# A change to a kernel

A Trainium2 kernel in Tile for eight cores. Each change is traced through the code before it is run; then its result is given, and at the end why.

## The inputs

From the reference program:

~~~python
kernel_name = 'mk_flamingo_gated_d1_seqx_r8_d09cfa'
~~~

The reference program's inputs, by name, type and shape, before any split over the cores:

~~~text
x: bfloat16 [8, 56, 512]
ctx_4096: bfloat16 [8, 1500, 512]
mask_BxSxS2_ff0: bfloat16 [8, 56, 1500]
g_xattn: bfloat16 [1]
g_ffn: bfloat16 [1]
L0_xattn_wq: bfloat16 [512, 4096]
L0_xattn_wk: bfloat16 [512, 1024]
L0_xattn_wv: bfloat16 [512, 1024]
L0_xattn_wo: bfloat16 [4096, 512]
L0_ffn_A: bfloat16 [4, 16, 512]
L0_ffn_B: bfloat16 [4, 512, 16]
L0_ffn_Wr: bfloat16 [4, 512]
~~~

## The kernel

This version passes the check below.

~~~python
import numpy as np
import ml_dtypes
import concourse.bass as bass
import concourse.tile as tile
from concourse import mybir
from concourse.libnrt import PhysicalAddress, get_dma_mask_from_physical, logical_to_physical_core_id
BF = mybir.dt.bfloat16
F32 = mybir.dt.float32
AF = mybir.ActivationFunctionType
OP = mybir.AluOpType
ET = mybir.EngineType
S = 56
SK = 1500
NT = 12
D = 512
HKV = 8
G = 4
R = G * S
EPS = 1e-5
LIM = 1e20
SCALE = 1.0 / float(np.sqrt(np.float32(128.0)))
PIECE = [(0, 256), (256, 256), (512, 512), (1024, SK - 1024)]
LATE = 4
BIG = 1e30
SPAN = [(0, 512), (512, 512), (1024, SK - 1024)]
def input_shard_spec():
    b = ("core_a", "core_b", "hbm")
    return {
        "x": (b, None, None),
        "ctx_4096": (b, None, None),
        "mask_BxSxS2_ff0": (b, None, None),
    }
def _rope_tables():
    inv = 1.0 / 10000.0 ** (np.arange(0, 128, 2, dtype=np.float32) / 128.0)
    ang = np.arange(SK, dtype=np.float32)[None, :] * inv[:, None].astype(np.float32)
    c, s = np.cos(ang), np.sin(ang)
    cos = np.concatenate([c, c], 0)
    sin = np.concatenate([s, -s], 0)
    return cos.astype(ml_dtypes.bfloat16), sin.astype(ml_dtypes.bfloat16)
def kernel(tc, ins, outs):
    nc = tc.nc
    x, ctx, mask = ins["x"], ins["ctx_4096"], ins["mask_BxSxS2_ff0"]
    wq, wk, wv, wo = (ins["L0_xattn_" + n] for n in ("wq", "wk", "wv", "wo"))
    A, B, Wr = ins["L0_ffn_A"], ins["L0_ffn_B"], ins["L0_ffn_Wr"]
    out = outs[0]
    cos_np, sin_np = _rope_tables()
    cos_d = nc.inline_tensor(cos_np, name="cosT")
    sin_d = nc.inline_tensor(sin_np, name="sinT")
    idf_d = nc.inline_tensor(np.eye(128).astype(np.float32), name="identf")
    with (
        tc.sbuf_pool(name="const", bufs=1) as cp,
        tc.sbuf_pool(name="work", bufs=2) as wp,
        tc.sbuf_pool(name="small", bufs=1) as sp,
        tc.psum_pool(name="ps_proj", bufs=3) as pproj,
        tc.psum_pool(name="ps_s", bufs=2) as pss,
        tc.psum_pool(name="ps_o", bufs=1) as pso,
    ):
        ident = cp.tile([128, 128], BF, name="ident")
        identf = cp.tile([128, 128], F32, name="identf")
        xs = cp.tile([64, D], BF, name="xs")
        ctxT = cp.tile([128, 4, NT * 128 + 16], BF, name="ctxT")
        wk_s = cp.tile([128, 4, 1024], BF, name="wk_s")
        wv_s = cp.tile([128, 4, 1024], BF, name="wv_s")
        wq_s = cp.tile([128, 4, 4096], BF, name="wq_s")
        wo_s = [cp.tile([128, 16, D], BF, name="wo_s0"), cp.tile([128, 8, D], BF, name="wo_s1")]
        cosT = cp.tile([128, SK], BF, name="cosT_s")
        sinT = cp.tile([128, SK], BF, name="sinT_s")
        mask_s = cp.tile([2 * S, NT * 128], BF, name="mask_s")
        mT = cp.tile([128, NT, 64], BF, name="mT")
        emT = cp.tile([128, NT, S], BF, name="emT")
        aw = cp.tile([80, D + 256], BF, name="aw")
        aT = cp.tile([128, 6, 80], BF, name="aT")
        bn = cp.tile([128, 4, 128], BF, name="bn")
        gts = cp.tile([128, 2], BF, name="gts")
        KT = [cp.tile([128, NT * 128], BF, name=f"KT{h}") for h in range(HKV)]
        V = cp.tile([128, 4, NT, 256], BF, name="V")
        qT = [cp.tile([128, 2, R], BF, name=f"qT{p}") for p in range(4)]
        attnT = cp.tile([128, HKV, R], BF, name="attnT")
        xT = cp.tile([128, 4, 64], BF, name="xT")
        xn = cp.tile([64, D], BF, name="xn")
        x0T = cp.tile([128, 4, 64], BF, name="x0T")
        ones = cp.tile([128, 128], BF, name="ones")
        bones = cp.tile([128, 128], BF, name="bones")
        tg = cp.tile([128, 2], F32, name="tg")
        rt = cp.tile([128, 1], F32, name="rt")
        awT = cp.tile([128, 4, 74], F32, name="awT")
        Bt = cp.tile([128, 4, 128], BF, name="Bt")
        half = cp.tile([S, 1], F32, name="half")
        epst = cp.tile([S, 1], F32, name="epst")
        invd = cp.tile([128, 1], F32, name="invd")
        m8 = sp.tile([S, 20], F32, name="m8")
        invb = cp.tile([128, 1], BF, name="invb")
        rng = sp.tile([128, 17], F32, name="rng")
        okr = sp.tile([128, 17], F32, name="okr")
        okn = sp.tile([128, 1], F32, name="okn")
        okflag = sp.tile([1, 1], mybir.dt.int32, name="okflag")
        ctx_b = ctx[0]
        wk_r = wk[:, :].rearrange("(c p) n -> p c n", p=128)
        wv_r = wv[:, :].rearrange("(c p) n -> p c n", p=128)
        wq_r = wq[:, :].rearrange("(c p) n -> p c n", p=128)
        wo_r = wo[:, :].rearrange("(h p) n -> p h n", p=128)
        for a, n in PIECE:
            back = -n % 16
            assert back in (0, LATE)
            nc.sync.dma_start_transpose(ctxT[:, :, a : a + n + back], ctx_b[a - back : a + n, :])
        nc.scalar.dma_start(wk_s[:, :2, :256], wk_r[:, :2, :256])
        nc.scalar.dma_start(wk_s[:, 2:, :256], wk_r[:, 2:, :256])
        nc.scalar.dma_start(wv_s[:, :, :256], wv_r[:, :, :256])
        nc.gpsimd.memset(xs[32:64, :], 0.0)
        nc.gpsimd.memset(xn[32:64, :], 0.0)
        nc.gpsimd.memset(mask_s[32:64, :], 0.0)
        nc.gpsimd.memset(bn[:, :, 64:], 0.0)
        nc.gpsimd.memset(aw[64:, :D], 0.0)
        nc.gpsimd.memset(mask_s[:, SK:], -1e9)
        nc.sync.dma_start(xs[:S, :], x[0])
        nc.sync.dma_start(cosT[:], cos_d[:, :])
        nc.sync.dma_start(sinT[:], sin_d[:, :])
        nc.vector.memset(ones[:], 1.0)
        nc.vector.memset(ctxT[:, :, SK + LATE :], 0.0)
        nc.sync.dma_start(wq_s[:, :, :768], wq_r[:, :, :768])
        st = sp.tile([S, 6], F32, name="st")
        mv = sp.tile([S, 2], F32, name="mv")
        ve = sp.tile([S, 1], F32, name="ve")
        rs = sp.tile([S, 1], F32, name="rs")
        def norm_x():
            nc.vector.bn_stats(st[:], xs[:S, :])
            nc.vector.bn_aggr(mv[:], st[:])
            nc.vector.tensor_scalar(ve[:], mv[:, 1:2], EPS, None, op0=OP.add)
            nc.gpsimd.tensor_tensor(rs[:], ve[:], half[:], op=OP.pow)
            nc.vector.tensor_scalar(xn[:S, :], xs[:S, :], mv[:, 0:1], rs[:], op0=OP.subtract, op1=OP.mult)
            nc.sync.dma_start_transpose(xT[:], xn[:])
            load_rest()
        def load_rest():
            nc.sync.dma_start(wq_s[:, :, 768:1024], wq_r[:, :, 768:1024])
            nc.sync.dma_start(wk_s[:, :, 256:512], wk_r[:, :, 256:512])
            nc.sync.dma_start(mask_s[:S, :SK], mask[0])
            nc.sync.dma_start(wv_s[:, :, 256:], wv_r[:, :, 256:])
            nc.sync.dma_start(gts[:, 0:1], ins["g_xattn"][None, 0:1].to_broadcast([128, 1]))
            nc.sync.dma_start(gts[:, 1:2], ins["g_ffn"][None, 0:1].to_broadcast([128, 1]))
            nc.sync.dma_start_transpose(mT[:], mask_s[:64, :])
            nc.sync.dma_start(wk_s[:, :, 512:], wk_r[:, :, 512:])
            for p in range(1, 4):
                nc.sync.dma_start(wq_s[:, :, 1024 * p : 1024 * p + 1024], wq_r[:, :, 1024 * p : 1024 * p + 1024])
            nc.sync.dma_start(identf[:], idf_d[:, :])
            nc.sync.dma_start(aw[:64, :D], A[:, :, :].rearrange("e r f -> (e r) f"))
            nc.sync.dma_start(aw[64:68, :D], Wr[:, :])
            for e in range(4):
                nc.sync.dma_start(bn[:, :, 16 * e : 16 * e + 16], B[e].rearrange("(c p) r -> p c r", p=128))
            nc.sync.dma_start(mask_s[S:, :SK], mask[0])
            nc.sync.dma_start_transpose(x0T[:], xs[:])
            nc.sync.dma_start_transpose(Bt[:], bn[:].rearrange("p c r -> p (c r)"))
        def load_last():
            asum = sp.tile([80, 1], F32, name="asum")
            nc.vector.tensor_reduce(asum[:], aw[:, :D], axis=mybir.AxisListType.X, op=OP.add)
            nc.vector.tensor_scalar(asum[:], asum[:], 1.0 / D, None, op0=OP.mult)
            nc.vector.tensor_scalar(aw[:, D : D + 128], ones[:80, :], asum[:], None, op0=OP.mult)
            nc.vector.scalar_tensor_tensor(
                aw[:, D + 128 :], ones[:80, :], asum[:], aw[:, D : D + 128], op0=OP.mult, op1=OP.subtract
            )
            nc.sync.dma_start_transpose(aT[:], aw[:])
            nc.sync.dma_start(wo_s[0][:], wo_r[:, :16, :])
            nc.sync.dma_start(wo_s[1][:], wo_r[:, 16:24, :])
            wo_s.append(cp.tile([128, 8, D], BF, name="wo_s2"))
            nc.sync.dma_start(wo_s[2][:], wo_r[:, 24:32, :])
        def kproj(h, kraw, span, cs=(0, 1, 2, 3), pk=None):
            a, n = span
            o = a + (LATE if a >= 1024 else 0)
            if cs[0] == 0:
                pk = pproj.tile([128, 512], F32, name="pk", tag="pj")
            for c in cs:
                nc.tensor.matmul(
                    pk[:, :n], wk_s[:, c, 128 * h : 128 * h + 128], ctxT[:, c, o : o + n],
                    start=c == 0, stop=c == 3,
                )
            if cs[-1] == 3:
                nc.scalar.copy(kraw[:, a : a + n], pk[:, :n])
            return pk
        def krope_cos(h, kraw, a=0, n=SK):
            nc.gpsimd.tensor_tensor(KT[h][:, a : a + n], kraw[:, a : a + n], cosT[:, a : a + n], op=OP.mult)
        def krope_sin(t2, kraw, half_, a=0, n=SK):
            lo, hi = (0, 64) if half_ == 0 else (64, 0)
            nc.vector.tensor_tensor(
                t2[lo : lo + 64, a : a + n], kraw[hi : hi + 64, a : a + n], sinT[hi : hi + 64, a : a + n], op=OP.mult
            )
        def krope_add(h, t2, a=0, n=SK, eng=nc.vector):
            eng.tensor_tensor(KT[h][:, a : a + n], KT[h][:, a : a + n], t2[:, a : a + n], op=OP.add)
        def qproj(p):
            pq = pproj.tile([128, 2, R], F32, name="pq", tag="pj")
            for j in range(8):
                h = 8 * p + j
                for c in range(4):
                    nc.tensor.matmul(
                        pq[:, j // 4, S * (j % 4) : S * (j % 4) + S],
                        wq_s[:, c, 128 * h : 128 * h + 128], xT[:, c, :S],
                        start=c == 0, stop=c == 3,
                    )
            qr = wp.tile([128, 8, S], BF, name="qr", bufs=1)
            nc.scalar.copy(qr[:], pq[:].rearrange("p a (g s) -> p (a g) s", s=S))
            return qr
        def qrope(p, qr):
            t1 = wp.tile([128, 8, S], BF, name="qt1", bufs=1)
            t2 = wp.tile([128, 8, S], BF, name="qt2", bufs=1)
            cb = cosT[:, None, :S].to_broadcast([128, 8, S])
            nc.vector.tensor_tensor(t1[:], qr[:], cb, op=OP.mult)
            nc.vector.tensor_tensor(t2[0:64], qr[64:128], sinT[64:128, None, :S].to_broadcast([64, 8, S]), op=OP.mult)
            nc.vector.tensor_tensor(t2[64:128], qr[0:64], sinT[0:64, None, :S].to_broadcast([64, 8, S]), op=OP.mult)
            nc.vector.tensor_tensor(qT[p][:].rearrange("p a (g s) -> p (a g) s", s=S), t1[:], t2[:], op=OP.add)
        def vproj(p, t, mid=None):
            pv = pproj.tile([128, 2, 256], F32, name="pv", tag="pj")
            for j in range(2):
                o = 128 * (t + j) + (LATE if t >= 8 else 0)
                for c in range(4):
                    nc.tensor.matmul(
                        pv[:, j, :], ctxT[:, c, o : o + 128],
                        wv_s[:, c, 256 * p : 256 * p + 256], start=c == 0, stop=c == 3,
                    )
                if mid and j == 0:
                    mid()
            nc.scalar.copy(V[:, p, t : t + 2, :], pv[:])
        def scores(h, P, g):
            ps = pss.tile([128, 2, 512], F32, name="ps")
            for j in range(4):
                t = 4 * g + j
                nc.tensor.matmul(
                    ps[:, j // 2, R * (j % 2) : R * (j % 2) + R],
                    KT[h][:, 128 * t : 128 * t + 128], qT[h // 2][:, h % 2, :],
                    start=True, stop=True,
                )
            nc.scalar.activation(
                P[:, 4 * g : 4 * g + 4, :].rearrange("p (a b) r -> p a (b r)", b=2),
                ps[:, :, : 2 * R], AF.Exp, scale=SCALE,
            )
        def pmask(P, g):
            Pv = P[:, 4 * g : 4 * g + 4, :].rearrange("p t (g s) -> p t g s", s=S)
            nc.vector.tensor_tensor(
                Pv, Pv, emT[:, 4 * g : 4 * g + 4, None, :].to_broadcast([128, 4, G, S]), op=OP.mult
            )
        def psum_a(P, eng):
            a1 = wp.tile([128, 4, R], BF, name="a1")
            eng.tensor_tensor(a1[:], P[:, 0:4], P[:, 4:8], op=OP.add)
            return a1
        def psum_b(h, P, a1, tag="a2"):
            a2 = wp.tile([128, 4, R], BF, name="a2", tag=tag, bufs=2 if tag == "a1" else 1)
            nc.vector.tensor_tensor(a2[:], a1[:], P[:, 8:12], op=OP.add)
            a3 = wp.tile([128, 2, R], BF, name="a3", bufs=1)
            nc.vector.tensor_tensor(a3[:], a2[:, 0:2], a2[:, 2:4], op=OP.add)
            a4 = wp.tile([128, R], BF, name="a4")
            nc.vector.scalar_tensor_tensor(
                a4[:], a3[:, 0], 1.0, a3[:, 1], op0=OP.mult, op1=OP.add, accum_out=rng[:, 8 + h : 9 + h]
            )
            return a4
        def pv_mm(h, P, po, ts):
            for t in ts:
                nc.tensor.matmul(
                    po, V[:, h // 2, t, 128 * (h % 2) : 128 * (h % 2) + 128], P[:, t, :],
                    start=t == 0, stop=t == NT - 1,
                )
        def recip(h, a4, accum=True):
            pl = pproj.tile([128, R], F32, name="pl", tag="pj")
            nc.tensor.matmul(pl[:], ones[:], a4[:], start=True, stop=True)
            ln = wp.tile([128, R], F32, name="ln", bufs=1)
            nc.scalar.activation(ln[:], pl[:], AF.Ln)
            rc = wp.tile([128, R], F32, name="rc")
            if accum:
                nc.scalar.activation(rc[:], ln[:], AF.Exp, scale=-1.0, accum_out=rng[:, h : h + 1])
            else:
                nc.scalar.activation(rc[:], ln[:], AF.Exp, scale=-1.0)
            return rc
        def fold(h, a4, af):
            lo, hi = (0, 64) if h % 2 == 0 else (64, 0)
            sh = wp.tile([128, R], BF, name="sh", tag="a3", bufs=1)
            nc.vector.tensor_copy(sh[lo : lo + 64], a4[hi : hi + 64])
            nc.vector.tensor_tensor(af[lo : lo + 64], a4[lo : lo + 64], sh[lo : lo + 64], op=OP.add)
        def recip2(h, af):
            pl = pproj.tile([128, R], F32, name="pl", tag="pj")
            nc.tensor.matmul(pl[:], bones[:], af[:], start=True, stop=True)
            ln = wp.tile([128, R], F32, name="ln", bufs=1)
            nc.scalar.activation(ln[:], pl[:], AF.Ln)
            rc = [wp.tile([128, R], F32, name="rc") for _ in range(2)]
            nc.scalar.activation(rc[0][:], ln[:], AF.Exp, scale=-1.0, accum_out=rng[:, h : h + 1])
            return rc
        def spread(rc):
            nc.vector.tensor_copy(rc[1][64:128], rc[0][64:128])
            nc.vector.tensor_copy(rc[1][0:64], rc[0][64:128])
            nc.vector.tensor_copy(rc[0][64:128], rc[0][0:64])
        def norm(h, po, rc):
            nc.vector.scalar_tensor_tensor(
                attnT[:, h, :], po, tg[:, 0:1], rc[:], op0=OP.mult, op1=OP.mult
            )
        def wo_mm(pw, first, last, hfs=(0, 1)):
            for hf in hfs:
                for hd in range(first, last):
                    w, i = (0, hd) if hd < 16 else (hd // 8 - 1, hd % 8)
                    for oc in range(2):
                        a = 256 * hf + 128 * oc
                        nc.tensor.matmul(
                            pw[hf][:, oc, :], wo_s[w][:, i, a : a + 128],
                            attnT[:, hd // G, S * (hd % G) : S * (hd % G) + S],
                            start=hd == 0 and oc == 0, stop=hd == 31, skip_group_check=True,
                        )
        def warm2(n):
            pz2 = pss.tile([128, 512], F32, name="pz2", tag="ps")
            for _ in range(n):
                nc.tensor.matmul(pz2[:, :128], ones[:], ones[:], start=True, stop=True)
        def ffn(pw, check, y):
            x1T = sp.tile([128, 4, S], F32, name="x1T")
            x1q = sp.tile([128, 4, S], BF, name="x1q")
            for hf in range(2):
                c = slice(2 * hf, 2 * hf + 2)
                nc.vector.tensor_tensor(x1T[:, c, :], pw[hf][:], x0T[:, c, :S], op=OP.add)
                nc.scalar.activation(x1q[:, c, :], x1T[:, c, :], AF.Square)
            if check:
                nc.vector.tensor_scalar(okr[:], rng[:], LIM, 0.0, op0=OP.is_le, op1=OP.add, accum_out=okn[:])
            pf = pproj.tile([S, 10], F32, name="pf", tag="pj")
            for c in range(4):
                nc.tensor.matmul(pf[:], x1T[:, c, :], awT[:, c, 64:74], start=c == 0, stop=c == 3)
            psq = pproj.tile([S, 1], F32, name="psq", tag="pj")
            for c in range(4):
                nc.tensor.matmul(psq[:], x1q[:, c, :], invb[:], start=c == 0, stop=c == 3)
            pmid = pproj.tile([64, S], F32, name="pmid", tag="pj")
            for c in range(4):
                nc.tensor.matmul(pmid[:], awT[:, c, 0:64], x1T[:, c, :], start=c == 0, stop=c == 3)
            px1 = pso.tile([S, 512], F32, name="px1", tag="po")
            for c in range(4):
                nc.tensor.transpose(px1[:, 128 * c : 128 * c + 128], x1T[:, c, :], identf[:])
            if check:
                pok = pss.tile([1, 1], F32, name="pok", tag="ps")
                nc.tensor.matmul(pok[:], okn[:], invd[:], start=True, stop=True)
            nb = sp.tile([S, 1], F32, name="nb")
            nc.vector.scalar_tensor_tensor(nb[:], pf[:, 8:9], pf[:, 9:10], epst[:], op0=OP.mult, op1=OP.add)
            nc.vector.max(m8[:, 12:20], pf[:, 0:8])
            lnv = sp.tile([S, 1], F32, name="lnv")
            nc.scalar.activation(lnv[:], psq[:], AF.Ln, bias=nb[:])
            rstd = sp.tile([S, 1], F32, name="rstd")
            nc.scalar.activation(rstd[:], lnv[:], AF.Exp, scale=-0.5)
            lr = sp.tile([S, 8], F32, name="lr")
            nc.vector.match_replace(lr[:], m8[:, 0:16:2], pf[:, 0:8], BIG)
            dl = sp.tile([S, 4], F32, name="dl")
            nc.vector.tensor_scalar(dl[:], pf[:, 0:4], m8[:, 12:13], None, op0=OP.subtract)
            dk = sp.tile([S, 4], F32, name="dk")
            nc.vector.scalar_tensor_tensor(dk[:], lr[:, 0:4], BIG, dl[:], op0=OP.subtract, op1=OP.add)
            ek = sp.tile([S, 4, 16], BF, name="ek")
            es = sp.tile([S, 1], F32, name="es")
            nc.scalar.activation(ek[:], dk[:, :, None].to_broadcast([S, 4, 16]), AF.Exp, scale=rstd[:])
            x1 = sp.tile([S, D], F32, name="x1")
            nc.scalar.copy(x1[:], px1[:])
            mid = sp.tile([64, S], F32, name="mid")
            nc.vector.tensor_copy(mid[:], pmid[:])
            nc.vector.tensor_reduce(es[:], ek[:, :, 0], axis=mybir.AxisListType.X, op=OP.add)
            er = sp.tile([S, 1], F32, name="er")
            nc.vector.reciprocal(er[:], es[:])
            if check:
                nc.vector.tensor_scalar(okflag[:], pok[:], 17.0 * 128.0 / D, None, op0=OP.is_equal)
            pg = pproj.tile([64, S], F32, name="pg", tag="pj")
            nc.tensor.matmul(pg[:], ek[:].rearrange("p e r -> p (e r)"), ident[:S, :S], start=True, stop=True)
            mgT = sp.tile([64, S], BF, name="mgT")
            nc.vector.tensor_tensor(mgT[:], pg[:], mid[:], op=OP.mult)
            f = sp.tile([S, 1], F32, name="f")
            nc.vector.tensor_scalar(f[:], er[:], rstd[:], rt[:S, :], op0=OP.mult, op1=OP.mult)
            pd = [pss.tile([S, 256], F32, name=f"pd{j}", tag="ps") for j in range(2)]
            for j in range(2):
                nc.tensor.matmul(pd[j][:], mgT[:], Bt[:64, 2 * j : 2 * j + 2, :].rearrange("p c o -> p (c o)"), start=True, stop=True)
            for j in range(2):
                nc.vector.scalar_tensor_tensor(
                    y[j], pd[j][:], f[:], x1[:, 256 * j : 256 * j + 256],
                    op0=OP.mult, op1=OP.add,
                )
        pz = pso.tile([128, 512], F32, name="pz", tag="po")
        def warm(n):
            for _ in range(n):
                nc.tensor.matmul(pz[:, :128], ones[:], ones[:], start=True, stop=True)
        with tc.manual_schedule(engines={ET.PE, ET.Activation, ET.DVE, ET.Pool}):
            nc.scalar.preload_act_table_set("natural_log_exp_and_others")
            for h in range(HKV):
                nc.gpsimd.memset(KT[h][:, SK:], 0.0)
            nc.gpsimd.memset(half[:], -0.5)
            nc.gpsimd.memset(rng[:, 0:8], 0.0)
            nc.gpsimd.memset(bones[:], 0.0)
            for lo in (0, 64):
                nc.gpsimd.memset(bones[lo : lo + 64, lo : lo + 64], 1.0)
            nc.gpsimd.memset(awT[:, :, 72:73], -1.0 / D)
            nc.gpsimd.memset(awT[:, :, 73:74], 1.0 / D)
            nc.gpsimd.memset(epst[:], EPS)
            nc.gpsimd.memset(invd[:], 1.0 / D)
            nc.gpsimd.memset(m8[:, 0:12], 3.0e38)
            nc.gpsimd.memset(invb[:], 1.0 / D)
            kr = {}
            for h in range(2):
                kr[h] = wp.tile([128, SK], BF, name="kraw")
            warm(27)
            pks = [kproj(h, kr[h], PIECE[0], (0, 1)) for h in range(2)]
            for h in range(2):
                kproj(h, kr[h], PIECE[0], (2, 3), pks[h])
            for h in range(2):
                kproj(h, kr[h], PIECE[1])
            vproj(0, 0)
            vproj(0, 2)
            for h in range(2):
                kproj(h, kr[h], PIECE[2])
            vproj(0, 4)
            vproj(0, 6)
            for h in range(2):
                kproj(h, kr[h], PIECE[3])
            norm_x()
            t2 = wp.tile([128, SK], BF, name="t2", bufs=1)
            for a, n in SPAN:
                krope_cos(0, kr[0], a, n)
            for a, n in SPAN:
                krope_sin(t2, kr[0], 0, a, n)
                krope_sin(t2, kr[0], 1, a, n)
                krope_add(0, t2, a, n)
            vproj(0, 8)
            krope_cos(1, kr[1])
            vproj(0, 10)
            qr = qproj(0)
            qrope(0, qr)
            t2 = wp.tile([128, SK], BF, name="t2", bufs=1)
            krope_sin(t2, kr[1], 0)
            krope_sin(t2, kr[1], 1)
            krope_add(1, t2)
            kr[2] = wp.tile([128, SK], BF, name="kraw")
            for j in range(3):
                kproj(2, kr[2], SPAN[j])
            krope_cos(2, kr[2])
            nc.scalar.activation(emT[:], mT[:, :, :S], AF.Exp)
            nc.scalar.activation(
                attnT[:, 0:3, :].rearrange("p a (t s) -> p (a t) s", s=S), mT[:, :, :S], AF.Exp, scale=0.5
            )
            gc = sp.tile([128, 2], F32, name="gc")
            nc.vector.tensor_scalar(gc[:], gts[:], 20.0, -20.0, op0=OP.min, op1=OP.max)
            ge = sp.tile([128, 2], F32, name="ge")
            nc.scalar.activation(ge[:], gc[:], AF.Exp, scale=2.0)
            nc.vector.tensor_scalar(ge[:], ge[:], 1.0, None, op0=OP.add)
            gr = sp.tile([128, 2], F32, name="gr")
            nc.vector.reciprocal(gr[:], ge[:])
            nc.vector.tensor_scalar(tg[:], gr[:], -2.0, 1.0, op0=OP.mult, op1=OP.add)
            nc.vector.tensor_scalar(rt[:], tg[:, 1:2], 4.0, None, op0=OP.mult)
            vplan = {
                0: [[], [(1, 0)], [(1, 2)]],
                1: [[(1, 4)], [(1, 6)], [(1, 8)]],
                2: [[(1, 10)], [(2, 0)], [(2, 2)]],
                3: [[], [(2, 4)], [(2, 6)]],
                4: [[], [(2, 8)], [(2, 10)]],
                5: [[(3, 0)], [(3, 2)], [(3, 4)]],
                6: [[(3, 6)], [(3, 8)], [(3, 10)]],
            }
            Ps, pos = {}, {}
            qr = None
            a1 = a4 = None
            rcs = {}
            for h in range(HKV - 1):
                p = h // 2
                Ps[h] = wp.tile([128, NT, R], BF, name="P")
                if h + 3 < HKV:
                    kr[h + 3] = wp.tile([128, SK], BF, name="kraw")
                rope = h + 2 < HKV
                if rope:
                    t2 = wp.tile([128, SK], BF, name="t2", bufs=1)
                for g in range(3):
                    scores(h, Ps[h], g)
                    if g == 0:
                        if h > 2 and h % 2 == 1:
                            norm(h - 2, pos[h - 2], rcs[h - 2])
                        if h > 0:
                            pmask(Ps[h - 1], 2)
                            if not rope:
                                pmask(Ps[h], 0)
                            a4 = psum_b(h - 1, Ps[h - 1], a1)
                        if h % 2 == 1:
                            af = wp.tile([128, R], BF, name="af", bufs=1)
                            po2 = pso.tile([128, 2, 256], F32, name="po2", tag="po")
                            pos[h - 1], pos[h] = po2[:, 0, :R], po2[:, 1, :R]
                        if h > 0:
                            fold(h - 1, a4, af)
                        if h % 2 == 1:
                            qrope(p + 1, qr)
                        if rope:
                            pmask(Ps[h], 0)
                            krope_sin(t2, kr[h + 2], 0)
                        elif h + 2 == HKV:
                            krope_add(h + 1, t2, eng=nc.gpsimd)
                    if g == 0 and h == 5:
                        every = cp.tile([S, 2, 8, 256], BF, name="every", tag="wk_s")
                        nc.gpsimd.memset(every[:], 0.0)
                    if g == 1:
                        pmask(Ps[h], 1)
                        a1 = psum_a(Ps[h], nc.gpsimd if h < HKV - 2 else nc.vector)
                        if rope:
                            krope_sin(t2, kr[h + 2], 1)
                            if h + 3 < HKV:
                                krope_add(h + 2, t2)
                    if h + 3 < HKV:
                        kproj(h + 3, kr[h + 3], SPAN[g])
                    pair = g == 2 and h > 0 and h % 2 == 0
                    if pair and rope:
                        rcs[h - 2], rcs[h - 1] = recip2(h - 2, af)
                        spread((rcs[h - 2], rcs[h - 1]))
                    for vp, t in vplan[h][g]:
                        if pair and not rope:
                            vproj(vp, t, lambda: rcs.update(zip((h - 2, h - 1), recip2(h - 2, af))))
                        else:
                            vproj(vp, t)
                    if h > 0:
                        pv_mm(h - 1, Ps[h - 1], pos[h - 1], range(4 * g, 4 * g + 4))
                    if pair and rope:
                        norm(h - 2, pos[h - 2], rcs[h - 2])
                if h + 3 < HKV:
                    krope_cos(h + 3, kr[h + 3])
                if h % 2 == 0 and p < 3:
                    qr = qproj(p + 1)
                if h == 0:
                    mz = attnT[:, 3:6, :]
                    nc.vector.tensor_scalar(mz, attnT[:, 0:3, :], 0.0, None, op0=OP.is_equal)
                    nc.vector.scalar_tensor_tensor(mz, attnT[:, 0:3, :], 3e-7, mz, op0=OP.is_ge, op1=OP.add)
                    mcnt = sp.tile([128, 1], F32, name="mcnt")
                    nc.vector.scalar_tensor_tensor(
                        mz, attnT[:, 0:3, :], 148.0, mz, op0=OP.is_le, op1=OP.mult, accum_out=mcnt[:]
                    )
                    nc.vector.tensor_scalar(rng[:, 16:17], mcnt[:], float(NT * S), 1e30, op0=OP.is_lt, op1=OP.mult)
                if h == 1:
                    load_last()
                if h == 2:
                    for part, src in ((4, aT[:, 0:4, 0:68]), (5, awT[:, :, 0:68])):
                        nc.vector.tensor_tensor(
                            awT[:, :, 0:68], src, aT[:, part : part + 1, 0:68].to_broadcast([128, 4, 68]), op=OP.subtract
                        )
                    nc.gpsimd.tensor_copy(awT[:, :, 68:72], awT[:, :, 64:68])
                    nc.gpsimd.tensor_copy(ident[:], identf[:])
            h = HKV - 1
            Ps[h] = wp.tile([128, NT, R], BF, name="P")
            pmask(Ps[h - 1], 2)
            a2 = wp.tile([128, 4, R], BF, name="a2", bufs=1)
            nc.gpsimd.tensor_tensor(a2[:], a1[:], Ps[h - 1][:, 8:12], op=OP.add)
            nc.gpsimd.tensor_tensor(a2[:, 0:2], a2[:, 0:2], a2[:, 2:4], op=OP.add)
            a46 = wp.tile([128, R], BF, name="a4")
            nc.gpsimd.tensor_tensor(a46[:], a2[:, 0], a2[:, 1], op=OP.add)
            spread((rcs[h - 3], rcs[h - 2]))
            norm(h - 2, pos[h - 2], rcs[h - 2])
            norm(h - 3, pos[h - 3], rcs[h - 3])
            pos[h - 1] = pso.tile([128, R], F32, name="po")[:]
            scores(h, Ps[h], 0)
            scores(h, Ps[h], 1)
            pw = [pproj.tile([128, 2, S], F32, name=f"pw{j}", tag="pj") for j in range(2)]
            pmask(Ps[h], 0)
            pmask(Ps[h], 1)
            a1 = psum_a(Ps[h], nc.vector)
            wo_mm(pw, 0, 6)
            scores(h, Ps[h], 2)
            pmask(Ps[h], 2)
            wo_mm(pw, 6, 12)
            a4 = psum_b(h, Ps[h], a1, "a1")
            pv_mm(h - 1, Ps[h - 1], pos[h - 1], range(NT))
            pos[h] = pss.tile([128, R], F32, name="po7", tag="ps")[:]
            pv_mm(h, Ps[h], pos[h], range(5))
            rcs[h - 1] = recip(h - 1, a46)
            norm(h - 1, pos[h - 1], rcs[h - 1])
            pv_mm(h, Ps[h], pos[h], range(5, NT))
            wo_mm(pw, 12, 14)
            rcs[h] = recip(h, a4, False)
            wo_mm(pw, 14, 28)
            norm(h, pos[h], rcs[h])
            wo_mm(pw, 28, 32)
            a4c = wp.tile([128, R], BF, name="a3", bufs=1)
            nc.vector.tensor_scalar(a4c[:], a46[:], 1.0, 0.0, op0=OP.mult, op1=OP.add, accum_out=rng[:, 8 + h - 1 : 8 + h])
            rcc = wp.tile([128, R], F32, name="ln", bufs=1)
            nc.vector.tensor_scalar(rcc[:], rcs[h][:], 1.0, 0.0, op0=OP.mult, op1=OP.add, accum_out=rng[:, h : h + 1])
            yt = sp.tile([S, D], BF, name="yt")
            y = [yt[:, 256 * j : 256 * j + 256] for j in range(2)]
            ffn(pw, True, y)
        okv = nc.values_load(okflag[0:1, 0:1], min_val=0, max_val=1)
        with tc.If(okv == 0, preferred_fallthrough_block=False):
            pB = cp.tile([2 * S, NT * 128], BF, name="pB", tag="wv_s")
            nc.gpsimd.memset(pB[:, SK:], 0.0)
            sc = cp.tile([2 * S, SK], F32, name="sc", tag="ctxT")
            pT = cp.tile([128, NT, 2 * S], BF, name="pT", tag="wq_s")
            for h in range(HKV):
                for j in range(2):
                    q = qT[h // 2][:, h % 2, 2 * S * j : 2 * S * j + 2 * S]
                    for a, n in SPAN:
                        pk = pproj.tile([2 * S, 512], F32, name="fk", tag="pj")
                        nc.tensor.matmul(pk[:, :n], q, KT[h][:, a : a + n], start=True, stop=True)
                        nc.vector.scalar_tensor_tensor(
                            sc[:, a : a + n], pk[:, :n], SCALE, mask_s[:, a : a + n], op0=OP.mult, op1=OP.add
                        )
                    mx = sp.tile([2 * S, 4], F32, name="mx")
                    nc.vector.tensor_reduce(mx[:, 0:1], sc[:], axis=mybir.AxisListType.X, op=OP.max)
                    nc.vector.tensor_scalar(mx[:, 1:2], mx[:, 0:1], -1.0, None, op0=OP.mult)
                    nc.scalar.activation(pB[:, :SK], sc[:], AF.Exp, bias=mx[:, 1:2], accum_out=mx[:, 2:3])
                    nc.vector.reciprocal(mx[:, 3:4], mx[:, 2:3])
                    nc.vector.tensor_scalar(pB[:, :SK], pB[:, :SK], mx[:, 3:4], None, op0=OP.mult)
                    for t in range(0, NT, 6):
                        pt = pproj.tile([128, 6, 2 * S], BF, name="ft", tag="pj")
                        for i in range(6):
                            nc.tensor.transpose(
                                pt[:, i, :], pB[:, 128 * (t + i) : 128 * (t + i) + 128], ident[: 2 * S, : 2 * S]
                            )
                        nc.vector.tensor_copy(pT[:, t : t + 6, :], pt[:])
                    po = pso.tile([128, 2 * S], F32, name="fo", tag="po")
                    pv_mm(h, pT, po[:], range(NT))
                    nc.vector.tensor_scalar(
                        attnT[:, h, 2 * S * j : 2 * S * j + 2 * S], po[:], tg[:, 0:1], None, op0=OP.mult
                    )
            pw = [pproj.tile([128, 2, S], F32, name=f"fw{j}", tag="pj") for j in range(2)]
            wo_mm(pw, 0, 32)
            yft = sp.tile([S, D], BF, name="yft")
            yf = [yft[:, 256 * j : 256 * j + 256] for j in range(2)]
            ffn(pw, False, yf)
            for j in range(2):
                nc.gpsimd.tensor_copy(y[j], yf[j])
        out_r = out[:, :, :].rearrange("b s d -> s b d")
        nc.sync.dma_start(out=out[0], in_=yt[:])
        with tc.collective(replica_groups=[list(range(8))], shared_outs=[every[:]], sems=2) as cc:
            for arm in tc.SwitchCoreId([ET.Pool]):
                rank = arm.logical % 8
                chip = arm.logical - rank
                node = arm.node_id_4
                phys = [logical_to_physical_core_id(chip + r, node) for r in range(8)]
                to = PhysicalAddress.from_phys(phys[0], node_id=node)
                masks = [get_dma_mask_from_physical(p, phys[0]) for p in phys]
                for j in range(2):
                    cc.remote_dma(
                        every[:, j, rank, :], y[j], remote_sem=cc.sems[j],
                        pid=to.pnc, routing_id=to.rid, dma_engine_mask=masks[rank],
                    )
                if rank == 0:
                    total = sum(bin(m).count("1") for m in masks)
                    for j in range(2):
                        cc.wait_inc(cc.sems[j], total, acquire=[every[:, j]])
        for j in range(2):
            nc.sync.dma_start(out=out_r[:, 1:, 256 * j : 256 * j + 256], in_=every[:, j, 1:])
~~~

## The check

Each version is built for the chip and then run in the instruction-level simulator with its race detector on. The run must end, and the outputs must be finite and agree with the reference within bounds. A version can fail by a data race, a semaphore race, a deadlock, NaN or inf, wrong values, a read of memory that it has not written, or a refusal by the build. The simulator fills memory that was never written with NaN and refuses most reads of bytes that still belong to an earlier tile. Tile gives a tile its slot at its first write; tiles of one tag take their slots in the order in which the code first writes them, while other ready work may be reordered; a deadlock over slots is found when the kernel is built. The race detector takes semaphore waits and drains, with what follows from them, as order. Queue order serves between TensorE's matmuls and transposes, except in the row-tile case below; on another engine it does not order a compute instruction's write after an earlier compute instruction's read, whatever the distance. It also counts as data races, when nothing orders them, two engines on one PSUM bank and 32-partition quadrant, reads included; two matmuls from different row tiles of one tiling mode into one bank and quadrant; and two Pool instructions in which different Q7 cores both read or both write the same 16 partitions, the cores being counted from each operand's start partition. A wait on an engine's compute instruction covers its earlier compute instructions. Most reads of SBUF or PSUM bytes last written under another tensor's name are refused, padding included.

## Change 1, to the kernel above

~~~diff
--- before.py
+++ after.py
@@ -336,23 +336,23 @@
             lr = sp.tile([S, 8], F32, name="lr")
             nc.vector.match_replace(lr[:], m8[:, 0:16:2], pf[:, 0:8], BIG)
             dl = sp.tile([S, 4], F32, name="dl")
-            nc.vector.tensor_scalar(dl[:], pf[:, 0:4], m8[:, 12:13], None, op0=OP.subtract)
+            nc.vector.tensor_tensor(dl[:], pf[:, 0:4], m8[:, 12:13].to_broadcast([S, 4]), op=OP.subtract)
             dk = sp.tile([S, 4], F32, name="dk")
             nc.vector.scalar_tensor_tensor(dk[:], lr[:, 0:4], BIG, dl[:], op0=OP.subtract, op1=OP.add)
-            ek = sp.tile([S, 4, 16], BF, name="ek")
+            ek = sp.tile([S, 4], BF, name="ek")
             es = sp.tile([S, 1], F32, name="es")
-            nc.scalar.activation(ek[:], dk[:, :, None].to_broadcast([S, 4, 16]), AF.Exp, scale=rstd[:])
+            nc.scalar.activation(ek[:], dk[:], AF.Exp, scale=rstd[:])
             x1 = sp.tile([S, D], F32, name="x1")
             nc.scalar.copy(x1[:], px1[:])
             mid = sp.tile([64, S], F32, name="mid")
             nc.vector.tensor_copy(mid[:], pmid[:])
-            nc.vector.tensor_reduce(es[:], ek[:, :, 0], axis=mybir.AxisListType.X, op=OP.add)
+            nc.vector.tensor_reduce(es[:], ek[:], axis=mybir.AxisListType.X, op=OP.add)
+            if check:
+                nc.vector.tensor_scalar(okflag[:], pok[:], 17.0 * 128.0 / D, None, op0=OP.is_equal)
             er = sp.tile([S, 1], F32, name="er")
             nc.vector.reciprocal(er[:], es[:])
-            if check:
-                nc.vector.tensor_scalar(okflag[:], pok[:], 17.0 * 128.0 / D, None, op0=OP.is_equal)
             pg = pproj.tile([64, S], F32, name="pg", tag="pj")
-            nc.tensor.matmul(pg[:], ek[:].rearrange("p e r -> p (e r)"), ident[:S, :S], start=True, stop=True)
+            nc.tensor.matmul(pg[:], ek[:, :, None].to_broadcast([S, 4, 16]), ident[:S, :S], start=True, stop=True)
             mgT = sp.tile([64, S], BF, name="mgT")
             nc.vector.tensor_tensor(mgT[:], pg[:], mid[:], op=OP.mult)
             f = sp.tile([S, 1], F32, name="f")
~~~

### Trace

1. The hunks, in order.
 - `dl` changes from `tensor_scalar` with pointer scalar `m8[:, 12:13]` to `tensor_tensor` with that column broadcast to [S, 4].
 - `ek` shrinks from [S, 4, 16] to [S, 4] BF, pool `sp`, tag `ek`.
 - The Exp now reads `dk[:]` and writes 4 elements per partition.
 - `tensor_reduce` reads `ek[:]`.
 - The `okflag` compare moves ahead of `er`.
 - The `pg` matmul takes `ek[:, :, None].to_broadcast([S, 4, 16])` as stationary operand. No pool tag or semaphore is added.

2. Are the operands of the new `dl` legal? `pf[:, 0:4]` is PSUM F32 and `m8[:, 12:13]` is SBUF F32 with a step of 0 and a count of 4. The Trainium skill's PSUM page allows a VectorE instruction at most one tensor input from PSUM, and here there is exactly one. The hang clause for two SBUF inputs in different quadrants needs two SBUF tensors, so it is not met. All three operands start at partition 0 and cover 56 partitions.

3. Does `dl` read the right maximum? `nc.vector.max(m8[:, 12:20], pf[:, 0:8])` writes column 12 first, under the same tile name, before `dl` in the DVE order. Same-engine read-after-write on DVE needs a wait; Tile tracks the access to `m8` and emits it, whether the column is a scalar or a tensor. The value is pf[s, e] − max, element by element, as before.

4. Does the last reader of `pf` move? It is still `dl` on DVE. Tag `pj` has three slots, and `pf`, `psq`, `pmid` hold them when `pg` is wanted. Their readers `dl`, `lnv` and `mid` all precede `pg` without needing it, so whichever of the slots is taken comes free. No cycle over slots arises.

5. The Exp: `dk[:]` is [56, 4] F32, `ek[:]` is [56, 4] BF, scale is `rstd[:]` of [56, 1]. Input and output shapes agree. `dk` is written by the line above. Each value is the one formerly written 16 times, rounded to bf16 alike.

6. The reduction: `ek[:, :, 0]` had 4 elements at a step of 16; `ek[:]` has the same 4 at step 1. The output `es` is F32, so no low-precision accumulation. All 4 columns are written by the single Exp, so no unwritten byte is read.

7. The moved `okflag` compare. Its input `pok` comes from `nc.tensor.matmul(pok[:], okn[:], invd[:], ...)`, issued on PE before `pg`, and `okn` comes earlier on DVE. Thus DVE waits only on work that does not wait on `er`. Could the move touch a bank being written? `pok` sits in a `ps` slot; the next writers there are `pd[0]` and `pd[1]`, which follow `mgT` and so follow the compare on DVE, and Tile's release orders the slot. `okflag` is still written before `values_load`. In the second `ffn` call `check` is False and the line is absent, as before.

8. The `pg` matmul, for numbers. The contraction is over K = 56 partitions; M = 4·16 = 64, N = 56. Column 16·e + r of the stationary operand addresses `ek[:, e]` for every r: column 0 is e = 0, column 31 is e = 1, column 63 is e = 3. Times `ident[:S, :S]` this gives pg[16e + r, s] = ek[s, e], the former result. `mid` is [64, S], so `mgT` matches.

9. Is a 3-D stationary pattern with a step of 0 legal? The partition dimension stays dim 0 with one row per step; later dims are element steps, and the Trainium skill says operands are encoded as step/count pairs in a 4-D layout. FWL applies only at 128 weights, and this has 64; its column-step range is not at issue. The remaining question is whether the builder counts free elements (64) or looks at the second dim alone (4) against `pg`'s 64 partitions. Every other stationary operand in this kernel is flat, so no printed line closes that; the DoubleRow form takes a 3-D [K, 2, N] operand, which shows that a third dim as such is accepted. Some risk of a refusal stays.

10. Reuse in the fallback: the second `ffn` call writes a new `ek` of the same shape with bufs=1, after the first one's readers. Both dtypes in the matmul stay BF. SBUF use only falls.

11. Weighing: values, order, slots and quadrants all hold. The riskiest new access is the broadcast stationary read in `pg`; its bytes are all written by `nc.scalar.activation(ek[:], dk[:], ...)` and its pattern fits the encoding. A pass is expected, with a build refusal of that operand as the main alternative.

Verdict before the run: it passes the check (chance of passing: 80 in 100).

### Result

The version was refused by the build.

~~~text
AssertionError: matmul: the stationary operand (lhsT) lowers to [[4, 56], [1, 4], [0, 16]], which must be a [K, M] pattern with exactly one free dimension (got 3 dims including the partition dim); slice or rearrange lhsT so its free dims merge (the compiler back end: "RHS AP can only have one free dimension")
~~~

## Trying a fix

Step 9 named this refusal as the open risk. The three pairs [4, 56], [1, 4], [0, 16] are the partitions, expert step and zero-step repeat of `ek[:, :, None].to_broadcast([S, 4, 16])`. Steps 1 and 0 cannot merge into one free dimension. The repair must write 64 flat columns for `pg`; a copy from `ek` keeps the four-element Exp.

~~~diff
--- before.py
+++ after.py
@@ -353,5 +353,7 @@
             nc.vector.reciprocal(er[:], es[:])
             pg = pproj.tile([64, S], F32, name="pg", tag="pj")
-            nc.tensor.matmul(pg[:], ek[:, :, None].to_broadcast([S, 4, 16]), ident[:S, :S], start=True, stop=True)
+            ekr = sp.tile([S, 4, 16], BF, name="ekr", tag="x1q")
+            nc.vector.tensor_copy(ekr[:], ek[:, :, None].to_broadcast([S, 4, 16]))
+            nc.tensor.matmul(pg[:], ekr[:].rearrange("p e r -> p (e r)"), ident[:S, :S], start=True, stop=True)
             mgT = sp.tile([64, S], BF, name="mgT")
             nc.vector.tensor_tensor(mgT[:], pg[:], mid[:], op=OP.mult)
~~~

The stationary operand becomes a contiguous [56, 64] pattern with the former values, bf16 copied to bf16. `ekr` takes the slot of `x1q`, whose last readers are the earlier `psq` matmuls, so it adds no SBUF space and closes no wait cycle; 128 bytes fit its 448. The second `ffn` call reuses the slot after `pg`. The remaining risk is a fault hidden by the refusal, such as in the new `dl`, whose shapes and single PSUM input look sound. Chance of passing: 91 in 100.

The patched version passed the check.

The build accepts the flat stationary operand and the check passes with the changed `dl`, the four-element Exp and the moved `okflag` compare together; none was tested alone, and the patched version was not run on a chip. The patch cures the fault for the check. It gives up the direct broadcast read: `pg` now waits for a DVE copy that stands behind the reduction, the compare and `er`. No other printed stationary operand needs mending.

## Why change 1 failed

Outside the DoubleRow perf modes, the builder takes a stationary operand only as [K, M] with one free dimension. Two neighbouring free dims with counts above 1, as here, merge only if the outer step equals the inner step times the inner count; a repeat of step 0 inside such a dim of non-zero step never meets that. Before the change the Exp wrote the sixteen copies into memory, and `rearrange("p e r -> p (e r)")` merged steps 16 and 1 because 1 · 16 = 16.

On a chip. The build refuses this version, so no program exists and nothing reaches a chip.

The trace in hindsight. Step 9 went wrong. It reached the right operand and opened with the right question, then narrowed it to which count of elements the builder takes (64 or 4), where the rule counts free dims, and let "the DoubleRow form takes a 3-D [K, 2, N] operand, which shows that a third dim as such is accepted" carry it. DoubleRow is a separate perf mode, and a pattern that the ISA layout can encode is not for that reason one that the builder accepts as a stationary operand. Step 11 repeated this as "its pattern fits the encoding".

The printed code gave the warning: every other stationary operand has one free dimension after slicing, and the changed line itself had been flattened by `rearrange`. The patched version keeps the small `ek` and flattens a copy of it instead.

Step 8's arithmetic for `pg` holds, but concerns values only. Step 4 holds too: none of `dl`, `lnv` and `mid` depends on `pg`, so the slot that it waits for comes free.

To carry over. When a change gives a matmul's stationary operand a new access pattern, such as a step-0 broadcast in place of a materialised repeat, write out its [step, count] pairs and check that the free dims merge into one; a legal encoding elsewhere or in DoubleRow does not settle it.
